# A change to a kernel

A Trainium2 kernel in raw Bass for eight cores. Each change is traced through the code before it is run; then its result is given, and at the end why.

## The inputs

The reference program's inputs, by name, type and shape, before any split over the cores:

~~~text
x: float32 [64, 64, 64, 32]
L0_conv_w1r: float32 [32, 32, 16, 16, 16]
L0_conv_w1i: float32 [32, 32, 16, 16, 16]
L0_conv_w2r: float32 [32, 32, 16, 16, 16]
L0_conv_w2i: float32 [32, 32, 16, 16, 16]
L0_conv_w3r: float32 [32, 32, 16, 16, 16]
L0_conv_w3i: float32 [32, 32, 16, 16, 16]
L0_conv_w4r: float32 [32, 32, 16, 16, 16]
L0_conv_w4i: float32 [32, 32, 16, 16, 16]
L1_conv_grid: float32 [12]
L1_conv_W: float32 [32, 8]
L2_conv_W: float32 [4, 3, 3, 32, 32]
L2_conv_b: float32 [4, 32]
L3_conv_W: float32 [32, 32, 32, 32]
~~~

## The kernel

This version passes the check below. Parts that the changes do not touch are left out, as marked.

~~~python
from contextlib import ExitStack
import concourse.bass as bass
from concourse import mybir
F32 = mybir.dt.float32
BF16 = mybir.dt.bfloat16
ALU = mybir.AluOpType
ACT = mybir.ActivationFunctionType
AX_X = mybir.AxisListType.X
D = H = W = 64
C = 32
G = 16
PAIR = 2
# ... lines 13 to 15 left out
OP = OWN // PAIR
PARTS = 2
PART_PAIRS = OP // PARTS
M = 16
KH = 2 * M
KHP = M + 1
KW = M
M3 = 32
# ... lines 24 to 26 left out
ROW = W * C
# ... lines 28 to 35 left out
    def sb(self, name, shape, dt=F32):
        return self.ctx.enter_context(self.nc.sbuf_tensor(f"{self.tag}_{name}", shape, dt, side=self.side))
    def ps(self, name, cols=512):
        return self.ctx.enter_context(self.nc.psum_tensor(f"{self.tag}_{name}", [128, cols], F32))
    def sem(self, name):
        return self.ctx.enter_context(self.nc.semaphore(f"{self.tag}_{name}"))
# ... lines 42 to 73 left out
        ins = dve.bn_stats(st.bn[:, g, :], x[:, g * 128:g * 128 + 128])
# ... lines 75 to 105 left out
        ins = pe.matmul(st.pv[:, d2 * 32:d2 * 32 + 32], st.var[:, d2, :],
                        st.sq[:, :, :].rearrange("p g c -> p (g c)"), start=True, stop=True)
# ... lines 108 to 132 left out
class Layer0:
    QUARTER = NP // 4
# ... lines 135 to 139 left out
        pl = Places(nc, ctx, "L0")
# ... lines 141 to 152 left out
    def read_back(self, eng, spectra_dram, lo, hi, cut=0, cuts=1):
# ... lines 154 to 156 left out
        rows = PAIR * (hi - lo)
        at, many = 0, 2 * rows
        eng.dma_start(self.modes[4 * at + quarter:4 * (at + many - 1) + quarter + 1:4, cut * width:(cut + 1) * width],
                      spectra_dram[quarter].rearrange("r d h k f -> (r d) (h k f)")
                      [at:at + many, cut * width:(cut + 1) * width]).then_inc(self.modes_in, 16)
        self.read += 1
    def read_few(self, eng, spectra_dram, lo, hi, ri, first, last, sem):
# ... lines 164 to 166 left out
        at = ri * D // 4 + PAIR * (lo % self.QUARTER)
        start = 4 * at + quarter
        dst = self.modes[start:start + 4 * (many - 1) + 1:4, :].rearrange("p (a f) -> p a f", a=4)
        src = spectra_dram[quarter].rearrange("r d h k f -> (r d) (h k f)")[at:at + many].rearrange("p (a f) -> p a f", a=4)
        eng.dma_start(dst[:, :, first * 256:last * 256], src[:, :, first * 256:last * 256]).then_inc(sem, 16)
    def place(self, half):
        if half < self.FIRST:
            return half, None, 1
        turn, slot = divmod(half - self.FIRST, self.RING)
# ... lines 176 to 187 left out
def phase_forward(nc, x, consts, spectra_dram, l0):
    with ExitStack() as ctx:
        pl = Places(nc, ctx, "A")
        BUFS = 5
        last, (once, turned) = l0.w_buf[l0.EARLY], l0.once
        X = [once[:, 0:ROW], once[:, ROW:2 * ROW], last[:, 0:ROW], last[:, ROW:2 * ROW], pl.sb("x4", [128, ROW])[:]]
        XN = [turned[:, p * ROW:(p + 1) * ROW] for p in range(2)]
        rows = [pl.sb(f"rows{p}", [128, G, 2, PAIR * KHP]) for p in range(2)]
# ... lines 196 to 206 left out
        s_h, s_rows, s_w, s_z = pl.sem("h"), pl.sem("rows"), pl.sem("w"), pl.sem("z")
# ... lines 208 to 212 left out
        PIECE_AT = {2 + 7 * i // 4: divmod(i, l0.PIECES) for i in range(l0.EARLY * l0.PIECES)}
        READ_AT = {hi + 4 + cut: (hi - l0.QUARTER, hi, cut) for hi in (8, 16, 24) for cut in range(4)}
        def store(eng, n, signs):
            p, (quarter, at) = n % ZBUFS, divmod(n, l0.QUARTER)
            eng.wait_ge(s_z, 2 * (n + 1))
            for sign in signs:
                for ri in range(2):
                    lo = sign * 64 + ri * 32
                    dst = spectra_dram[quarter, ri, at * PAIR:(at + 1) * PAIR, :, :, sign * 128:sign * 128 + 128]
# ... lines 222 to 271 left out
        def _(act):
            def keep_rows(n, b):
# ... lines 274 to 277 left out
                act.activation(rows[n % 2][:, lo:hi].rearrange("p g r n -> p (g r n)"),
                               P_h[b][:, 0:(hi - lo) * 2 * PAIR * KHP], ACT.Copy).then_inc(s_rows, 1)
# ... lines 280 to 375 left out
        def _(pe):
# ... lines 377 to 401 left out
            def over_w(n):
# ... lines 403 to 405 left out
                for half in range(2):
                    for ri in range(2):
                        ins = pe.matmul(P_z[n % 2][half][:, 0:8 * PAIR * KHP], fw[:, ri, :],
                                        rows[n % 2][:, half * 8:half * 8 + 8, ri], start=(ri == 0), stop=(ri == 1))
# ... lines 410 to 422 left out
def phase_depth(nc, l0, keep, spectra_dram, images_dram):
    with ExitStack() as ctx:
        pl = Places(nc, ctx, "B")
        TILES, HALVES = 2 * KW, 4 * KW
        READS = l0.read
        T = pl.sb("t", [128, KH, C])
        SZ = [pl.sb(f"sz{p}", [128, 4, 8, 4, 2, 8]) for p in range(2)]
        cross = pl.sb("cross", [128, 128, 8])
        R = [pl.sb(f"r{p}", [128, 4, 2, C]) for p in range(2)]
        Y = [(pl, Places(nc, ctx, "B", side="right"))[p].sb(f"y{p}", [128, 2, 4, 4, C]) for p in range(2)]
# ... lines 433 to 444 left out
        def store_images(eng, g, groups):
            eng.wait_ge(s_y, 8 * g + 8)
            for kg in groups:
                eng.dma_start(dst[g, kg], Y[g % 2][kg * 32:kg * 32 + 2 * OWN].rearrange("p h k w o -> p h k (w o)")
                              ).then_inc(y_out[g % 2], 16)
        def operands(eng, copy, share, kw):
# ... lines 451 to 455 left out
            for k4 in (share, 2 + share):
                for rq in range(4):
                    role, q = divmod(rq, 2)
# ... lines 459 to 462 left out
        def _(sp):
# ... lines 464 to 468 left out
            for u in range(l0.FIRST, HALVES):
                before = l0.place(u)[1]
                sp.wait_ge(s_mm, before + 1)
# ... lines 472 to 474 left out
                if before > l0.RING:
# ... lines 476 to 493 left out
        def _(act):
            def copy(dst, src):
                return act.activation(dst, src, ACT.Copy)
            def keep_rows(t):
                kw, hh = divmod(t, 2)
# ... lines 499 to 543 left out
        def _(pe):
# ... lines 545 to 554 left out
            def products(t, half):
                u = 2 * t + half
                kw, hh = divmod(t, 2)
# ... lines 558 to 564 left out
                for k2 in range(2):
                    for s in range(2):
                        at = k2 * 512 + s * 256
                        for kg in range(4):
                            ins = pe.matmul(P_m[half][kg * 32:kg * 32 + 32, at:at + 256],
                                            SZ[kw % 2][:, 2 * half + k2, hh * 4 + kg, 2 * s:2 * s + 2]
                                            .rearrange("p r q b -> p (r q b)"), w[:, k2, kg, s],
                                            start=True, stop=True, tile_position=(0, kg * 32))
# ... lines 573 to 590 left out
class LayerConstants:
    KG = KNOTS // 4
    def __init__(self, nc, ctx, while_made, consts, params):
        pl, tmp = Places(nc, ctx, "K", side="right"), Places(nc, while_made, "M", side="right")
        KG = self.KG
# ... lines 596 to 601 left out
        self.SG = pl.sb("sg", [128, 16, (H + 2) * PAIR], BF16)
        self.WC = pl.sb("wc", [128, 3, 6, C], BF16)
# ... lines 604 to 607 left out
        self.CA, self.CB = pl.sb("ca", [128, KG, C]), pl.sb("cb", [128, KG, C])
# ... lines 609 to 611 left out
        self.BT, self.pick = tmp.sb("bt", [128, C]), tmp.sb("pick", [128, C])
        self.both = tmp.sb("both", [128, G])
        self.bias4 = tmp.sb("bias4", [128, 4 * C])
        self.wsp = tmp.sb("wsp", [128, BASES])
        self.w4, self.wsum = tmp.sb("w4", [128, 4 * 9, C]), tmp.sb("wsum", [128, 9 * C])
# ... lines 617 to 622 left out
    def loads(self):
        grid, spline_w, conv_w, conv_b = self.params
        jobs = [(self.gk[:], grid.rearrange("(o k) -> o k", o=1).broadcast_to([128, KNOTS]), self.s_param),
                (self.bias4[:], conv_b.rearrange("m c -> (m c)").rearrange("(o k) -> o k", o=1).broadcast_to([128, 4 * C]),
                 self.s_param)]
        jobs.append((self.w4[0:C], conv_w.rearrange("m a b c o -> c (m a b) o"), self.s_taps))
        for g in range(4):
            jobs.append((self.wsp[g * C:g * C + C], spline_w, self.s_param))
        for dst, name in ((self.gh, "gh0"), (self.gw, "gw0"), (self.fh, "fh3"), (self.fw, "fw3"), (self.ident, "ident"),
                          (self.gavg, "gavg"), (self.gsum, "gsum"), (self.avg, "avg"), (self.var, "var"), (self.dc, "dc3")):
            jobs.append((dst[:], self.consts[name], self.s_const))
        return jobs
    def spread_taps(self, eng):
        eng.wait_ge(self.s_taps, 16)
        for g in range(1, 4):
            eng.dma_start(self.w4[g * C:g * C + C], self.w4[0:C]).then_inc(self.s_param, 16)
# ... lines 639 to 641 left out
    def make(self, dve, tile):
# ... lines 643 to 647 left out
        elif tile == 13:
            self.conv_bias(dve)
        elif tile == 17:
            self.knot_products(dve)
        elif tile == 20:
            self.spline_pieces(dve)
        elif tile == 23:
            self.spline_middle(dve)
        elif tile == 26:
# ... lines 657 to 661 left out
    def conv_taps(self, dve):
# ... lines 663 to 667 left out
        for g in range(4):
            rows = slice(g * C, g * C + C)
            for dw in range(3):
                ins = dve.tensor_copy(self.WC[rows, :, g + 2 - dw, :], taps[rows, :, dw, :])
# ... lines 672 to 674 left out
    def own_channel(self, dve, to):
        for g in range(4):
            rows = slice(g * C, g * C + C)
            self.link(dve, dve.tensor_tensor(self.pick[rows], self.BT[rows], self.ident[rows, rows], ALU.mult))
# ... lines 679 to 714 left out
    def spline_weights(self, dve):
        mid = self.gk[:, MID:MID + 1]
        for k in range(4):
            rows, knots = slice(k * C, k * C + C), slice(k * self.KG, (k + 1) * self.KG)
            self.link(dve, dve.tensor_scalar(self.rel[rows], self.gk[rows, knots], mid[rows], None, ALU.subtract))
            self.link(dve, dve.tensor_scalar(self.far[rows], self.rel[rows], -1.0 if k < 2 else 1.0, None, ALU.mult))
            for g in range(self.KG):
                knot = k * self.KG + g
                self.link(dve, dve.tensor_scalar(self.CB[rows, g], self.ident[rows, rows], self.coef[rows, knot:knot + 1],
                                                 1.0 if k < 2 else -1.0, ALU.mult, ALU.mult))
                self.link(dve, dve.tensor_scalar(self.CA[rows, g], self.ident[rows, rows], self.coef[rows, knot:knot + 1],
                                                 self.far[rows, g:g + 1], ALU.mult, ALU.mult))
        self.link(dve, dve.tensor_scalar(self.low[:], self.rel[:], 0.0, None, ALU.min))
        self.link(dve, dve.tensor_scalar(self.high[:], self.rel[:], 0.0, None, ALU.max))
        self.link(dve, dve.tensor_scalar(self.shut[:], self.rel[:], -1.0, None, ALU.mult))
def phase_images(nc, x, keep, conv3_w, images_dram, spectra3_dram, mixed_dram, out):
    with ExitStack() as ctx:
        pl = Places(nc, ctx, "C")
        KG = keep.KG
        gh, gw, fh, fw, ident, gavg, gsum = keep.gh, keep.gw, keep.fh, keep.fw, keep.ident, keep.gavg, keep.gsum
        SG, WC, CA, CB, apart = keep.SG, keep.WC, keep.CA, keep.CB, keep.apart
        low, high, shut, dc = keep.low, keep.high, keep.shut, keep.dc
# ... lines 737 to 744 stand in the diff
        QK = [pl.sb(f"square{b}", [128, ROW])[:] for b in range(4)]
        X3 = [pl.sb(f"x3{i}", [128, ROW]) for i in range(OP)]
        hw = pl.sb("rows", [128, 4 * 512])
        Z = [pl.sb(f"z{p}", [128, G, PAIR * M3]) for p in range(2)]
        PA = [pl.ps(f"pa{k}") for k in range(3)]
        PB = [pl.ps(f"pb{k}") for k in range(2)]
        PF, PU = pl.ps("pf"), pl.ps("pu")
        P_s = pl.ps("pstat")
        st = RowStats(pl, P_s, keep.avg, keep.var)
        bn1 = pl.sb("bn1", [128, PAIR, 12])
        ms1 = pl.sb("ms1", [128, PAIR])
        vr1 = pl.sb("vr1", [128, PAIR])
# ... lines 757 to 772 left out
        ring = pl.sem("ring")
        free = [pl.sem(f"free{k}") for k in range(2)]
# ... lines 775 to 779 left out
        s_dev1, s_middle, s_lines = pl.sem("dev1s"), pl.sem("middles"), pl.sem("lines")
        first_in, first_pool = [[pl.sem(f"{name}{b}") for b in range(4)] for name in ("first_in", "first_pool")]
        sp_in, pool_in = [pl.sem(f"sp_in{h}") for h in range(2)], [pl.sem(f"pool_in{h}") for h in range(2)]
        s_w, s_q = pl.sem("ws"), pl.sem("qs")
        s_sum, s_sumu, s_ub = pl.sem("sums"), pl.sem("sums_u"), pl.sem("ubs")
        s_x2, s_pm2, s_mean2, s_sg, s_bar = pl.sem("x2s"), pl.sem("pm2s"), pl.sem("mean2s"), pl.sem("sgs"), pl.sem("bars")
        s_t = pl.sem("turned_back")
        s_cv = pl.sem("cv")
        s_x3 = pl.sem("x3s")
        xv = x.rearrange("(n d) h w c -> n h d (w c)", d=PAIR)
        outv = out.rearrange("(n d) h w c -> n h d (w c)", d=PAIR)
        TURNS, GROUPS = M3 // 4, M3 // 8
# ... lines 792 to 798 stand in the diff
        H3, BK = [[PB[0], PB[1]], [PU, P_s]], [*PA, PF]
        gw3 = pl.sb("gw3", [128, 128])
        s_h3, s_ai3, s_ai3_dve = pl.sem("h3"), pl.sem("ai3"), pl.sem("ai3_dve")
        w3_in = [pl.sem(f"w3_in{e}") for e in range(2)]
        xd_in = [pl.sem(f"xd_in{u}") for u in range(GROUPS)]
# ... lines 804 to 813 stand in the diff
        def last(i):
            return i == OP - 1
        def end(i):
            return i >= OP - 2
        assert OP == 4
        TAKEN = [("back0", 0, 2), ("turn", 0, 4), ("back0", 1, 2), ("turn", 1, 4)]
        for i in range(OP):
            if not end(i):
                TAKEN.append(("back0", i + 2, 2))
            if not first(i):
                TAKEN.append(("rows3", i - 1, 4))
# ... lines 825 to 842 stand in the diff
        def block_use(kind, i, b):
            return 4 * BLOCKS.index((kind, i)) + b
        def block_bank(kind, i, b):
            return PA[block_use(kind, i, b) % 3]
        def block_free(eng, kind, i, b):
            before = block_use(kind, i, b) - 3
            if before >= 0:
                (was, n), c = BLOCKS[before // 4], before % 4
                eng.wait_ge(s_x1 if was == "x1" else s_x3, 4 * n + c + 1)
        def squared(eng, i, n):
            eng.wait_ge(s_q, TILES * i + n + 1)
        def clamped(eng, i, half):
            eng.wait_ge(s_w, TILES * i + TILES // 2 * (half + 1))
        def copied(eng, i, b):
# ... lines 857 to 859 left out
            elif b % 2 == 0:
                eng.wait_ge(sp_in[b // 2], 16 * ON_SP * i)
                eng.wait_ge(pool_in[b // 2], 16 * (16 - ON_SP) * i)
        def copies(eng, i, lo, hi, at, cols, sem):
            for k, w4 in [divmod(n, 4) for n in range(lo, hi)]:
                eng.dma_start(TT[k * C:k * C + C, w4, at:at + cols], XT[i % 3][w4 * C:w4 * C + C, at:at + cols]
                              ).then_inc(sem, 16)
        def load_images(eng, i, images):
            for d2 in images:
                eng.dma_start(IM[i % 2][d2 * 64:d2 * 64 + 64], images_dram[i * PAIR + d2].rearrange("r k f -> (r k) f")
                              ).then_inc(im_in[i % 2], 16)
        def store_z(eng, i, p, channels):
            for l in range(2):
                k, before, use = bank_of("spectra3", i, l)
                eng.wait_ge(free[k], before + 1)
            for c2 in channels:
                for ri in range(2):
                    lo = c2 * 64 + ri * 32
                    at = i % PART_PAIRS * PAIR * M3
                    eng.dma_start(spectra3_dram[i // PART_PAIRS, :, :, c2, ri, at:at + PAIR * M3],
                                  Z[p][lo:lo + 32]).then_inc(z_out[p], 16)
        def load_spectra3(eng, e, u, turns, bands):
            for p in range(2):
                eng.wait_ge(z_out[p], 64 * (e + 1))
# ... lines 884 to 898 stand in the diff
            at = i % PART_PAIRS * PAIR
            for d2 in images:
                for ri in range(2):
                    eng.dma_start(IM3[i][d2 * 64 + ri * 32:d2 * 64 + ri * 32 + 32].rearrange("p (k n) -> p k n", k=4),
                                  mixed_dram[i // PART_PAIRS, :, :, ri, at + d2]).then_inc(im3_in[i], 16)
        def rows3_part(i, b2, d2):
            return AI3[i % 2][:, 8 * b2:8 * b2 + 8].rearrange("q g (h d) -> q (g h) d", d=PAIR)[:, :, d2]
        def rows3_kept(eng, i, b2):
            done = 4 * i + 2 * b2 + 2
            if i > PART_PAIRS:
                done -= 2
            elif i == PART_PAIRS:
# ... lines 911 to 913 left out
        def store_out(eng, i):
            eng.wait_ge(s_y3, 4 * i + 4)
            eng.dma_start(outv[i], Y3[i]).then_inc(y3_out, 16)
        @block.sync
        def _(sp):
            def load(i):
                if later(i):
                    sp.wait_ge(ring, bank_of("turn", i - 2, 3)[2])
# ... lines 922 to 928 left out
            def load_weights3(e):
                clamped(sp, OP - 1, e)
                sp.dma_start(TT[:, :, e * 1024:e * 1024 + 1024],
                             conv3_w[e * TURNS // 2:(e + 1) * TURNS // 2].rearrange("t p f -> p t f")).then_inc(w3_in[e], 16)
# ... lines 933 to 950 left out
            sp.dma_start(gw3[:], keep.consts["gw3"]).then_inc(table3_in, 16)
            load_weights3(0)
            sp.wait_ge(s_clear, 3)
            load_spectra3(sp, 0, 0, 6, range(4))
            load_weights3(1)
            sp.wait_ge(s_clear, 4)
            load_spectra3(sp, 0, 3, 2, range(4))
            store_z(sp, 2, 0, (0, 1))
            store_mixed(sp, 0, range(4))
            sp.wait_ge(s_sum, TILES * OP)
            load_mixed(sp, 0, (0, 1))
# ... lines 962 to 968 stand in the diff
            load_mixed(sp, 3, (0, 1))
            for i in range(1, OP):
                store_out(sp, i)
            sp.wait_ge(y3_out, 16 * OP)
        @block.gpsimd
        def _(pool):
            pool.memset(st.mhalf[:, :, :], -0.5).then_inc(st.s_mh, 1)
            pool.wait_ge(st.s_mh, 1)
            def channel_root(i):
                pool.wait_ge(s_ve1, i + 1)
                if not first(i):
# ... lines 980 to 986 left out
            def clear(u):
                if u < 2:
                    pool.wait_ge(ring, bank_of("turn", OP - 2 + u, 3)[2])
                elif u == 2:
                    pool.wait_ge(s_t, 4 * (OP - 1))
                    pool.wait_ge(s_sg, 2 * OP - 2)
# ... lines 993 to 999 left out
            for i in range(OP):
                if not last(i):
# ... lines 1002 to 1010 left out
        def _(act):
            def rows_back(i):
                for l in range(2):
                    k, before, use = bank_of("back0", i, l)
                    act.wait_ge(ring, use)
                    if l == 0 and not first(i):
                        act.wait_ge(s_y, 4 * i)
                    act.activation(AI[:, :, :, l], PB[k][:, :].rearrange("q (g h) -> q g h", g=8),
                                   ACT.Copy).then_inc(free[k], 1)
            def turned(i, blocks):
                for b in blocks:
                    k, before, use = bank_of("turn", i, b)
                    act.wait_ge(ring, use)
                    if b == 0 and i >= 3:
                        act.wait_ge(s_t, 4 * (i - 2))
                        act.wait_ge(s_sg, 2 * i - 4)
                    act.activation(XT[i % 3][:, b * 512:b * 512 + 512], PB[k][:, :], ACT.Copy).then_inc(free[k], 1)
            def rows3(i, parts):
                for l in parts:
                    k, before, use = bank_of("rows3", i, l)
                    act.wait_ge(ring, use)
                    if l == 0 and not first(i):
                        act.wait_ge(ring, bank_of("spectra3", i - 1, 1)[2])
                    act.activation(hw[:, l * 512:l * 512 + 512], PB[k][:, :], ACT.Copy).then_inc(free[k], 1)
            def after_conv(i, blocks):
                for b in blocks:
                    act.wait_ge(s_cv, 4 * i + b + 1)
                    act.activation(X3[i][:].rearrange("q (c w) -> q w c", w=W)[:, 16 * b:16 * b + 16],
                                   block_bank("x3", i, b)[:, :].rearrange("q (w c) -> q w c", c=C), ACT.Copy).then_inc(s_x3, 1)
            def square(i, n):
                if n >= 4 or not first(i):
# ... lines 1042 to 1060 stand in the diff
                    if b2 == 0 and i >= 2:
                        act.wait_ge(s_py3, 4 * (i - 1))
                    for d2 in range(1 if i == PART_PAIRS else PAIR):
                        act.activation(rows3_part(i, b2, d2), H3[b2][d2][:, :], ACT.Copy).then_inc(s_ai3, 1)
            load_images(act, 0, (1,))
            rows_back(0)
            turned(0, (0, 1, 2, 3))
            rows_back(1)
            act.wait_ge(s_tn, 2)
            copies(act, 0, 6, 11, 0, 512, first_in[0])
            turned(1, (0, 1, 2, 3))
            for i in range(OP):
                for n in range(TILES):
                    square(i, n)
                    if n == 3 and not end(i):
                        rows_back(i + 2)
                    if n in (5, 6, 7) and not first(i):
                        after_conv(i - 1, {5: (0,), 6: (1, 2), 7: (3,)}[n])
                    if n in (9, 10) and not first(i):
                        rows3(i - 1, {9: (0, 1), 10: (2, 3)}[n])
                    if n == 11 and not end(i):
# ... lines 1082 to 1098 stand in the diff
            for i in range(PART_PAIRS, OP):
                rows3_back(i)
        @block.vector
        def _(dve):
            def add_x1(i, blocks):
                if blocks[0] == 0:
                    dve.wait_ge(x_in[i % 2], 16 * (i // 2 + 1))
                xg = X[i % 2].rearrange("q (w o g) -> q g w o", o=4, g=8)
                for b in blocks:
                    dve.wait_ge(s_y, 4 * i + b + 1)
                    part = xg[:, 2 * b:2 * b + 2]
                    dve.tensor_tensor(part, block_bank("x1", i, b)[:, :].rearrange("q (g w o) -> q g w o", g=2, o=4), part,
                                      ALU.add).then_inc(s_x1, 1)
            def normalise(i):
                xi = XT[i % 3].rearrange("q (w h d) -> q d w h", h=H, d=PAIR)
                for half in range(2):
                    for b in (2 * half, 2 * half + 1):
                        k, before, use = bank_of("turn", i, b)
                        dve.wait_ge(free[k], before + 1)
# ... lines 1118 to 1123 left out
            def deviations(i):
# ... lines 1125 to 1131 left out
                dve.scalar_tensor_tensor(dd1[:], dv1[:], float(H * W // 16), dv1[:], ALU.mult,
# ... lines 1133 to 1140 left out
            def scale_in(i):
# ... lines 1142 to 1147 left out
                xi = XT[i % 3].rearrange("q (w h d) -> q d w h", h=H, d=PAIR)
# ... lines 1149 to 1153 left out
            def spectra(i):
# ... lines 1155 to 1161 left out
                for l in range(2):
                    k, before, use = bank_of("spectra3", i, l)
                    dve.wait_ge(ring, use)
                    dve.tensor_tensor(Z[p][:, l * 8:l * 8 + 8].rearrange("q g (d h) -> q g d h", d=PAIR),
                                      PB[k][:, :].rearrange("q (g d h) -> q g d h", g=8, d=PAIR),
                                      st.rstd[p][:, :, l * 8:l * 8 + 8].rearrange("q d g -> q g d").unsqueeze(3)
                                      .broadcast_to([128, 8, PAIR, M3]), ALU.mult).then_inc(free[k], 1)
# ... lines 1169 to 1176 left out
            def add_spline(i, b):
# ... lines 1178 to 1180 left out
                xi = XT[i % 3][:, b * 512:b * 512 + 512].rearrange("q (w h d) -> q d w h", h=H, d=PAIR)
                ui, fi = [t[:, :].rearrange("q (w h d) -> q d w h", h=H, d=PAIR) for t in (PU, PF)]
                ub = UB[:].rearrange("q d (w h) -> q d w h", h=H)
# ... lines 1184 to 1192 left out
            def signs(i):
# ... lines 1194 to 1200 left out
                for d2 in range(PAIR):
                    dve.tensor_scalar(SG[:, :, PAIR:PAIR + PAIR * H].rearrange("q w (h d) -> q d w h", d=PAIR)[:, d2],
                                      XT[i % 3].rearrange("q (w h d) -> q d w h", h=H, d=PAIR)[:, d2],
                                      bar[:, d2:d2 + 1], 0.5, ALU.is_ge, ALU.subtract).then_inc(s_sg, 1)
# ... lines 1205 to 1215 left out
            for i in range(OP):
                if not first(i):
                    add_spline(i - 1, 3)
                if not last(i):
# ... lines 1220 to 1222 left out
                if not last(i):
# ... lines 1224 to 1227 left out
                if not last(i):
# ... lines 1229 to 1231 left out
                if not last(i):
# ... lines 1233 to 1247 left out
                    add_x1(i + 2, (3,))
                add_spline(i, 2)
                if not first(i):
                    row_stats_end(dve, st, i - 1, (i - 1) % 2)
                if not last(i):
                    for n in range(3):
                        clamp(i + 1, n)
                if not first(i):
                    spectra(i - 1)
            add_spline(OP - 1, 3)
            signs(OP - 1)
            back_stats(OP - 1)
# ... lines 1260 to 1266 stand in the diff
                    dve.wait_ge(s_y3, 4 * (i - 1))
                if i == PART_PAIRS:
                    dve.wait_ge(s_py3, 4 * (i - 1))
                    for b2 in range(2):
                        dve.wait_ge(s_h3, 4 * i + 2 * b2 + 2)
                        dve.tensor_copy(rows3_part(i, b2, 1), H3[b2][1][:, :]).then_inc(s_ai3_dve, 1)
                for b in range(4):
                    dve.wait_ge(s_py3, 4 * i + b + 1)
                    dve.tensor_tensor(yg[:, 4 * b:4 * b + 4],
                                      BK[b][:, :].rearrange("q (g w o) -> q g w o", g=4, o=2),
                                      xg[:, 4 * b:4 * b + 4], ALU.add).then_inc(s_y3, 1)
        @block.tensor
        def _(pe):
            def back0(i):
                pe.wait_ge(im_in[i % 2], 32 * (i // 2 + 1))
                for l in range(2):
                    k, before, use = bank_of("back0", i, l)
                    if before:
                        pe.wait_ge(free[k], before)
                for g in range(8):
                    for ri in range(2):
                        for d2 in range(PAIR):
                            rows = slice(d2 * 64, d2 * 64 + 64)
                            ins = pe.matmul(PB[d2][ri * 64:ri * 64 + 64, g * 64:g * 64 + 64], IM[i % 2][rows, g::8],
                                            gh[rows, ri * 64:ri * 64 + 64], start=True, stop=True,
                                            tile_position=(d2 * 64, ri * 64))
                            if g == 7 and ri == 1:
                                ins.then_inc(ring, 1)
            def back0_w(i, blocks):
                if blocks[0] == 0:
                    for l in range(2):
                        k, before, use = bank_of("back0", i, l)
                        pe.wait_ge(free[k], before + 1)
                for b in blocks:
                    block_free(pe, "x1", i, b)
                    for half in range(2):
                        ins = pe.matmul(block_bank("x1", i, b)[:, half * 256:half * 256 + 256],
                                        AI[:, 2 * b + half].rearrange("q h d -> q (h d)"), gw[:, :], start=True, stop=True)
                    ins.then_inc(s_y, 1)
            def turn(i, blocks):
                if blocks[0] == 0:
                    pe.wait_ge(s_x1, 4 * i + 4)
                for b in blocks:
                    k, before, use = bank_of("turn", i, b)
                    if before:
                        pe.wait_ge(free[k], before)
                    for n in range(4):
                        at = (4 * b + n) * 128
                        ins = pe.transpose(PB[k][:, n * 128:n * 128 + 128], X[i % 2][:, at:at + 128], ident[:, :])
                    ins.then_inc(ring, 1)
# ... lines 1317 to 1324 left out
            def conv(i, b):
                if b == 0:
                    pe.wait_ge(s_sg, 2 * i + 2)
                lo, bank = b * 512, block_bank("x3", i, b)
                blocks = range(max(4 * b - 1, 0), min(4 * b + 5, 16))
                for blk in blocks:
                    c0 = max((4 * blk - 1) * C, lo)
                    c1 = min((4 * blk + 5) * C, lo + 512)
                    off = (4 * blk - 1) * C
                    for dh in range(3):
                        ins = pe.matmul(bank[:, c0 - lo:c1 - lo], SG[:, blk, PAIR * dh:PAIR * dh + 128],
# ... lines 1336 to 1338 left out
            def forward3(i, parts):
                if parts[0] == 0:
                    pe.wait_ge(s_x3, 4 * i + 4)
                for l in parts:
                    k, before, use = bank_of("rows3", i, l)
                    pe.wait_ge(free[k], before)
                    for n in range(8):
                        at = (8 * l + n) * W
                        for ri in range(2):
                            ins = pe.matmul(PB[k][ri * 64:ri * 64 + 64, n * 64:n * 64 + 64], X3[i][:, at:at + W],
                                            fh[:, ri * 64:ri * 64 + 64], start=True, stop=True, tile_position=(0, ri * 64))
                    ins.then_inc(ring, 1)
            def forward3_w(i, l):
                k, before, use = bank_of("spectra3", i, l)
                pe.wait_ge(free[k], before)
                for m in range(2):
                    row_bank, emptied, _ = bank_of("rows3", i, 2 * l + m)
                    pe.wait_ge(free[row_bank], emptied + 1)
                pe.wait_ge(st.s_own, i + 1)
                hv = hw[:].rearrange("q (g c n) -> q c g n", g=G, c=2)
                for c2 in range(2):
                    pe.matmul(PB[k][c2 * 64:c2 * 64 + 64, :], fw[:, :], hv[:, c2, l * 8:l * 8 + 8],
                              start=True, stop=False, skip_group_check=True, tile_position=(0, c2 * 64))
                pe.matmul(PB[k][:, 0:512:M3], dc[:, :], st.own[:, l * 8:l * 8 + 8].rearrange("q g d -> q (g d)"),
                          start=False, stop=True, skip_group_check=True).then_inc(ring, 1)
            def turn_back(i, b):
                pe.wait_ge(s_x2, 8 * i + 2 * b + 2)
                block_free(pe, "x3", i, b)
                for n in range(4):
                    at = (4 * b + n) * 128
                    ins = pe.matmul(block_bank("x3", i, b)[:, n * 128:n * 128 + 128], XT[i % 3][:, at:at + 128], ident[:, :],
                                    start=(n == 0), stop=False, is_transpose=True, skip_group_check=True)
                ins.then_inc(s_t, 1)
            def add_up(i, n):
# ... lines 1373 to 1376 left out
                for w4 in range(4):
                    ins = pe.matmul(PU[w4 * C:w4 * C + C, :], CB[:, g], QK[n % 4][:, w4 * 512:w4 * 512 + 512],
                                    start=(g == 0), stop=(g == KG - 1), tile_position=(0, w4 * C))
                if g == KG - 1:
                    ins.then_inc(s_sumu, 1)
                if g == 0 and (n > 0 or not first(i)):
                    pe.wait_ge(s_x2, 8 * i + 2 * b)
                for w4 in range(4):
                    ins = pe.matmul(PF[w4 * C:w4 * C + C, :], CA[:, g], QK[n % 4][:, w4 * 512:w4 * 512 + 512],
                                    start=(g == 0), stop=(g == KG - 1), tile_position=(0, w4 * C))
                ins.then_inc(s_sum, 1)
# ... lines 1388 to 1409 stand in the diff
                    pe.wait_ge(im3_in[i], 64)
                if i >= 1:
                    rows3_kept(pe, i - 1, b2)
                elif b2 == 0:
                    for l in range(2):
                        k, before, use = bank_of("spectra3", OP - 1, l)
                        pe.wait_ge(free[k], before + 1)
                else:
                    pe.wait_ge(s_ub, 8 * OP)
                    pe.wait_ge(st.s_vr, OP)
                for g in range(8):
                    for ri in range(2):
                        for d2 in range(PAIR):
                            rows, part = slice(d2 * 64, d2 * 64 + 64), slice(ri * 64, ri * 64 + 64)
                            ins = pe.matmul(H3[b2][d2][part, g * 64:g * 64 + 64], IM3[i][rows, 8 * b2 + g::16],
                                            gh[rows, part], start=True, stop=True, tile_position=(d2 * 64, ri * 64))
                            if g == 7 and ri == 1:
                                ins.then_inc(s_h3, 1)
            def over_w3(i, b):
                rows3_kept(pe, i, b // 2)
                if i == 0:
# ... lines 1431 to 1437 stand in the diff
                    ins = pe.matmul(BK[b][:, g * 128:g * 128 + 128], AI3[i % 2][:, 4 * b + g], gw3[:, :],
                                    start=True, stop=True)
                ins.then_inc(s_py3, 1)
            back0(0)
            back0_w(0, (0, 1, 2, 3))
            turn(0, (0, 1, 2, 3))
            back0(1)
            mean1_tensor(0)
            variance1_tensor(0)
            back0_w(1, (0, 1, 2, 3))
            turn(1, (0, 1, 2, 3))
            back0(2)
            for i in range(OP):
                for n in range(TILES):
# ... lines 1452 to 1456 left out
                    if n == 1 and not last(i):
# ... lines 1458 to 1461 left out
                    if n == 2 and not last(i):
# ... lines 1463 to 1465 left out
                    if n == 3 and not first(i):
                        conv(i - 1, 1)
                        conv(i - 1, 2)
                    if n == 4 and not first(i):
                        turn_back(i - 1, 3)
                        conv(i - 1, 3)
                    if n in (5, 6, 7) and not end(i):
                        back0_w(i + 2, {5: (0, 1), 6: (2,), 7: (3,)}[n])
                    if n in (6, 7) and not first(i):
                        forward3(i - 1, {6: (0, 1), 7: (2, 3)}[n])
                    if n == 8 and not first(i):
# ... lines 1477 to 1484 stand in the diff
                        for l in range(2):
                            forward3_w(i - 1, l)
                    if n == 11:
                        turn_back(i, 0)
# ... lines 1489 to 1496 stand in the diff
            conv(OP - 1, 3)
            forward3(OP - 1, (0, 1, 2, 3))
            row_mean_tensor(pe, st, OP - 1)
            forward3_w(OP - 1, 0)
            row_variance_tensor(pe, st, OP - 1)
            forward3_w(OP - 1, 1)
            pe.wait_ge(table3_in, 48)
            for i in range(MIX_AFTER):
                for b2 in range(2):
# ... lines 1506 to 1513 stand in the diff
                for b in range(4):
                    over_w3(i, b)
            over_h3(PART_PAIRS, 0)
            over_h3(PART_PAIRS, 1)
            for b2 in range(2):
                for b in (2 * b2, 2 * b2 + 1):
                    over_w3(PART_PAIRS, b)
                over_h3(OP - 1, b2)
            for b in range(4):
                over_w3(OP - 1, b)
def tables():
# ... lines 1525 to 1549 left out
    quarter, at, part = np.meshgrid(np.arange(4), np.arange(D // 4), np.arange(2), indexing="ij")
    out["fd0"] = np.zeros((128, 128))
    out["fd0"][4 * (D // 4 * part + at) + quarter] = depth[part * D + quarter * (D // 4) + at]
# ... lines 1553 to 1558 left out
    k3 = np.arange(M3)
    c3, s3 = cis(k3, n, H)
# ... lines 1561 to 1563 left out
    weight = np.where(k3 == 0, 1.0, 2.0)[:, None] / (H * W)
    order = k3.reshape(M3 // 4, 4).T.reshape(-1)
# ... lines 1566 to 1568 left out
    out["var"] = np.stack([np.repeat((np.arange(128) % 2 == d)[:, None], 128, 1) / (H * W * 2.0)
# ... lines 1570 to 1573 left out
    out["gsum"] = same / (H * W * 2.0)
    out["ident"] = np.eye(128)
    out["dc3"] = np.zeros((128, 128))
    out["dc3"][:, 0::64] = -H * W / 128 * (H * W * 2.0)
    out["diag8"] = (np.arange(128)[:, None] % 8 == np.arange(8)[None, :]).astype(float)
    return {k: np.ascontiguousarray(v, dtype=np.float32) for k, v in out.items()}
def build(nc, args, consts, out):
# ... lines 1581 to 1583 left out
    images = scratch("images", [OWN, 2, KH, KW * C])
    spectra3 = scratch("spectra3", [PARTS, M3, G, 2, 2, PART_PAIRS * PAIR * M3])
    mixed = scratch("mixed", [PARTS, M3, 4, 2, PART_PAIRS * PAIR, M3 // 4 * C])
    params = (args["L1_conv_grid"], args["L1_conv_W"], args["L2_conv_W"], args["L2_conv_b"])
    with ExitStack() as kept:
# ... lines 1589 to 1594 left out
        phase_images(nc, args["x_own"], keep, args["L3_conv_W"], images, spectra3, mixed, out)
_WHOLE = ["x", "L1_conv_grid", "L1_conv_W", "L2_conv_W", "L2_conv_b"]
def weight_tiles(inputs):
    import numpy as np
    tiles = np.empty((KW, 2, 2, 2, 2, 2, 2, G // 2, 2, 4, 2, C, M // 2), np.float32)
    for n in range(4):
        dh, hh = divmod(n, 2)
        for role, part in enumerate("ri"):
# ... lines 1603 to 1605 left out
            w = w.reshape(2, G // 2, 2, C, 2, M // 2, 4, 2, 2, KW)
            tiles[:, hh, :, :, role, :, :, :, :, :, dh] = w.transpose(9, 7, 4, 0, 2, 1, 8, 6, 3, 5)
    return tiles.reshape(4 * KW, 128, 4096)
def kernel(**inputs):
# ... lines 1610 to 1620 left out
    args["L3_conv_W"] = shared("L3_conv_W", "in_L3_conv_W", np.ascontiguousarray(
        np.asarray(inputs["L3_conv_W"]).reshape(M3, M3 // 4, 4, C, C).transpose(1, 2, 3, 0, 4).reshape(M3 // 4, 128, M3 * C)))
    args["x_own"] = nc.dram_tensor("in_x_own", (OWN, H, W, C), F32, kind="ExternalInput").ap()
# ... lines 1624 to 1628 left out
    out = nc.dram_tensor("out_y", (OWN, H, W, C), F32, kind="ExternalOutput").ap()
    build(nc, args, consts, out)
    in_maps = []
    for core in range(CORES):
        own = slice(core * OWN, core * OWN + OWN)
        in_maps.append({**arrays, "in_x_own": np.ascontiguousarray(arrays["in_x"][own]),
# ... lines 1635 to 1637 left out
~~~

## The check

Each version is built for the chip and then run in the instruction-level simulator with its race detector on. The run must end, and the outputs must be finite and agree with the reference within bounds. A version can fail by a data race, a semaphore race, a deadlock, NaN or inf, wrong values, a read of memory that it has not written, or a refusal by the build. The simulator fills memory that was never written with NaN and refuses most reads of bytes that still belong to an earlier tile. The race detector takes semaphore waits and drains, with what follows from them, as order. Queue order serves between TensorE's matmuls and transposes, except in the row-tile case below; on another engine it does not order a compute instruction's write after an earlier compute instruction's read, whatever the distance. It also counts as data races, when nothing orders them, two engines on one PSUM bank and 32-partition quadrant, reads included; two matmuls from different row tiles of one tiling mode into one bank and quadrant; and two Pool instructions in which different Q7 cores both read or both write the same 16 partitions, the cores being counted from each operand's start partition. A wait on an engine's compute instruction covers its earlier compute instructions. Most reads of SBUF or PSUM bytes last written under another tensor's name are refused, padding included.

## Change 1, to the kernel above

~~~diff
--- before.py
+++ after.py
@@ -737,8 +737,9 @@
         mid, f0, slope0 = keep.gk[:, MID:MID + 1], keep.f0, keep.slope0
         four = pl.sb("four", [128, 4, ROW])
         X = [four[:, p] for p in range(2)]
-        IM = [pl.sb(f"im{p}", [128, 512]) for p in range(2)]
-        AI = pl.sb("ai", [128, 8, H, PAIR])
+        early = pl.sb("early", [128, ROW])
+        IM = [early[:, p * 512:p * 512 + 512] for p in range(2)]
+        AI = early[:, 1024:ROW].rearrange("q (g h d) -> q g h d", g=8, d=PAIR)
         XT = [pl.sb(f"xt{p}", [128, ROW])[:] for p in range(2)] + [four[:, 2]]
         TT = pl.sb("copies", [128, 4, ROW])
         WK = [four[:, 3]] + [pl.sb(f"wk{b}", [128, ROW])[:] for b in (1, 2)]
@@ -792,7 +793,8 @@
         MIX_AFTER = 1
         XD = four[:].rearrange("p u f -> p (u f)").rearrange("p (t k n h) -> p t k n h", t=TURNS, k=4, h=M3)
         WD = [TT[:, t % 4, t // 4 * 1024:t // 4 * 1024 + 1024].rearrange("p (h o) -> p h o", h=M3) for t in range(TURNS)]
-        GS = [XT[1 - e].rearrange("p (s t o) -> p s t o", t=TURNS, o=C) for e in range(PARTS)]
+        GS = [[tile.rearrange("p (s t o) -> p s t o", t=TURNS, o=C) for tile in tiles]
+              for tiles in ((XT[1], early[:]), (XT[0], hw[:]))]
         IM3 = [QK[i // 2][:, i % 2 * M3 * C:(i % 2 + 1) * M3 * C] for i in range(OP)]
         Y3 = [QK[2], QK[3], X3[0][:], X3[1][:]]
         AI3 = [WK[1 + p].rearrange("p (g n) -> p g n", g=16) for p in range(2)]
@@ -804,10 +806,10 @@
         mixed_out = [pl.sem(f"mixed_out{e}") for e in range(PARTS)]
         im3_in = [pl.sem(f"im3_in{i}") for i in range(OP)]
         y3_out, s_clear, table3_in = pl.sem("y3_out"), pl.sem("clear"), pl.sem("table3_in")
-        s_mix, s_mixed = pl.sem("mix"), pl.sem("mixed")
+        s_mix, s_mixed, s_mixed_dve = pl.sem("mix"), pl.sem("mixed"), pl.sem("mixed_dve")
         s_py3, s_y3 = pl.sem("py3"), pl.sem("y3")
         src3 = spectra3_dram.rearrange("e (t k) g c r f -> e k (g c) t (r f)", k=4)
-        dst3 = mixed_dram.rearrange("e (s j) k r d n -> e j (k r d) s n", j=4)
+        dst3 = mixed_dram.rearrange("e (x s j) k r d n -> e x j (k r d) s n", x=2, j=2)
         block = ctx.enter_context(nc.Block())
         def first(i):
             return i == 0
@@ -825,18 +827,21 @@
             if not end(i):
                 TAKEN.append(("turn", i + 2, 4))
             if last(i):
-                TAKEN.append(("mix3", 0, 2))
+                TAKEN.append(("mix3", 0, 4))
             if not first(i):
                 TAKEN.append(("spectra3", i - 1, 2))
-        TAKEN += [("mix3", 2, 2), ("rows3", OP - 1, 4), ("spectra3", OP - 1, 2)]
+        TAKEN += [("mix3", 4, 4), ("rows3", OP - 1, 4), ("spectra3", OP - 1, 2)]
         TURN_OF = {(what, i): sum(t[2] for t in TAKEN[:at]) for at, (what, i, _) in enumerate(TAKEN)}
         def bank_of(what, i, l):
             n = TURN_OF[what, i] + l
             return n % 2, n // 2, n + 1
-        def mix3_use(u):
-            return bank_of("mix3", u // 2 * 2, u % 2)
-        def mix3_bank(e, u):
-            return BK[u] if e else PB[mix3_use(u)[0]]
+        def mix3_use(t):
+            return bank_of("mix3", t // 4 * 4, t % 4)
+        def mix3_bank(e, t):
+            return BK[t % 4] if e else PB[mix3_use(t)[0]]
+        def mix3_kept(eng, t):
+            eng.wait_ge(s_mixed, t + 1)
+            eng.wait_ge(s_mixed_dve, t + 1)
         TILES = 4 * KG
         ON_SP = 10
         BLOCKS = [("x1", 0), ("x1", 1), ("x1", 2), ("x3", 0), ("x1", 3), ("x3", 1), ("x3", 2), ("x3", 3)]
@@ -884,15 +889,17 @@
             for k in bands:
                 eng.dma_start(XD[k * C:k * C + C, 2 * u:2 * u + turns, k].rearrange("q t n h -> q t (n h)"),
                               src3[e, k][:, 2 * u:2 * u + turns]).then_inc(xd_in[u], 16)
+        def mixed_half(e, t, x):
+            return mix3_bank(e, t)[:, :].rearrange("q (s x o) -> q x s o", x=2, o=C)[:, x]
         def store_mixed(eng, e, rows):
             if e == 0:
-                for u in (2, 3):
-                    k, before, use = mix3_use(u)
+                for t in (TURNS - 2, TURNS - 1):
+                    k, before, use = mix3_use(t)
                     eng.wait_ge(free[k], before + 1)
             else:
-                eng.wait_ge(s_mixed, GROUPS)
-            for j in rows:
-                eng.dma_start(dst3[e, j], GS[e][j * 32:j * 32 + 32].rearrange("q s t o -> q s (t o)")
+                mix3_kept(eng, TURNS - 1)
+            for x, j in [divmod(row, 2) for row in rows]:
+                eng.dma_start(dst3[e, x, j], GS[e][x][j * 64 + x:j * 64 + 64:2].rearrange("q s t o -> q s (t o)")
                               ).then_inc(mixed_out[e], 16)
         def load_mixed(eng, i, images):
             eng.wait_ge(mixed_out[i // PART_PAIRS], 16 * 4)
@@ -962,7 +969,7 @@
             store_z(sp, 3, 1, (0,))
             load_mixed(sp, 1, (0, 1))
             for u in (0, 2):
-                sp.wait_ge(ring, mix3_use(u + 1)[2])
+                sp.wait_ge(ring, mix3_use(2 * u + 3)[2])
                 load_spectra3(sp, 1, u, 4, (0, 1))
             store_mixed(sp, 1, (0, 1))
             load_mixed(sp, 2, (0,))
@@ -1042,19 +1049,19 @@
                     act.wait_ge(s_sum, TILES * i + n - 3)
                 act.wait_ge(s_w, TILES * i + n + 1)
                 act.activation(QK[n % 4], WK[n % 3], ACT.Square, bias=shut[:, n % KG:n % KG + 1]).then_inc(s_q, 1)
-            def keep_mixed(e, groups):
-                for u in groups:
-                    k, before, use = mix3_use(u)
+            def keep_mixed(e, turns):
+                for t in turns:
+                    k, before, use = mix3_use(t)
                     if e == 0:
                         act.wait_ge(ring, use)
                     else:
-                        act.wait_ge(s_mix, u + 1)
-                    if (e, u) == (1, 0):
+                        act.wait_ge(s_mix, t + 1)
+                    if (e, t) == (1, 0):
                         act.wait_ge(s_t, 4 * OP)
                         act.wait_ge(s_sg, 2 * OP)
-                    act.activation(GS[e][:, :, 2 * u:2 * u + 2].rearrange("q s t o -> q t s o"),
-                                   mix3_bank(e, u)[:, :].rearrange("q (t s o) -> q t s o", t=2, o=C),
-                                   ACT.Copy).then_inc(s_mixed if e else free[k], 1)
+                    for x in range(1 if e else 2):
+                        ins = act.activation(GS[e][x][:, :, t], mixed_half(e, t, x), ACT.Copy)
+                    ins.then_inc(s_mixed if e else free[k], 1)
             def rows3_back(i):
                 for b2 in range(2):
                     act.wait_ge(s_h3, 4 * i + 2 * b2 + 2)
@@ -1082,17 +1089,17 @@
                         turned(i + 2, (0, 1, 2, 3))
                     if n == 11 and last(i):
                         keep_mixed(0, (0, 1))
-            keep_mixed(0, (2, 3))
+            keep_mixed(0, range(2, TURNS))
             after_conv(OP - 1, (0, 1, 2, 3))
             rows3(OP - 1, (0, 1, 2, 3))
             store_z(act, OP - 1, 1, (1,))
             rows3_back(0)
             for u in (0, 2):
-                act.wait_ge(ring, mix3_use(u + 1)[2])
+                act.wait_ge(ring, mix3_use(2 * u + 3)[2])
                 load_spectra3(act, 1, u, 4, (2, 3))
-            keep_mixed(1, (0, 1))
+            keep_mixed(1, range(4))
             store_out(act, 0)
-            keep_mixed(1, (2, 3))
+            keep_mixed(1, range(4, TURNS))
             store_mixed(act, 1, (2, 3))
             rows3_back(1)
             load_mixed(act, 2, (1,))
@@ -1260,7 +1267,13 @@
             row_stats_middle(dve, st, OP - 1)
             row_stats_end(dve, st, OP - 1, 1)
             spectra(OP - 1)
+            def keep_mixed(t):
+                dve.wait_ge(s_mix, t + 1)
+                dve.tensor_copy(GS[1][1][:, :, t], mixed_half(1, t, 1)).then_inc(s_mixed_dve, 1)
             for i in range(OP):
+                if i == MIX_AFTER:
+                    for t in range(TURNS):
+                        keep_mixed(t)
                 xg = X3[i][:].rearrange("q (o g w) -> q g w o", o=2, g=16)
                 yg = Y3[i].rearrange("q (w o g) -> q g w o", o=2, g=16)
                 if i >= 2:
@@ -1388,22 +1401,23 @@
             def mean2_tensor(i):
                 pe.wait_ge(s_x2, 8 * i + 8)
                 pe.matmul(pm2, gsum[:, :], sum2[:].rearrange("q b d -> q (b d)"), start=True, stop=True).then_inc(s_pm2, 1)
-            def mix3(e, u):
-                if u % (GROUPS // 2) == 0:
-                    pe.wait_ge(w3_in[u // (GROUPS // 2)], 16)
-                if (e, u) in ((0, 0), (0, 3), (1, 0), (1, 2)):
-                    pe.wait_ge(xd_in[u], 128 if (e, u) == (1, 0) else 64)
-                bank = mix3_bank(e, u)
-                if e == 1:
-                    pe.wait_ge(s_y3, 4 * (MIX_AFTER - 1) + u + 1)
+            def mix3(e, t):
+                if t % (TURNS // 2) == 0:
+                    pe.wait_ge(w3_in[t // (TURNS // 2)], 16)
+                if (e, t) in ((0, 0), (0, 6), (1, 0), (1, 4)):
+                    pe.wait_ge(xd_in[t // 2], 128 if (e, t) == (1, 0) else 64)
+                bank = mix3_bank(e, t)
+                if e == 0:
+                    pe.wait_ge(free[mix3_use(t)[0]], mix3_use(t)[1])
+                elif t < 4:
+                    pe.wait_ge(s_y3, 4 * (MIX_AFTER - 1) + t + 1)
                 else:
-                    pe.wait_ge(free[mix3_use(u)[0]], mix3_use(u)[1])
-                for t in range(2):
-                    for h in range(M3):
-                        at, row = (t * TURNS + h // 4) * C, h % 4 * 32
-                        ins = pe.matmul(bank[row:row + 32, at:at + C],
-                                        XD[:, 2 * u + t].rearrange("q k n h -> q (k n) h")[:, :, h], WD[2 * u + t][:, h],
-                                        start=True, stop=True, tile_position=(0, row))
+                    mix3_kept(pe, t - 4)
+                rows = XD[:, t].rearrange("q k n h -> q (k n h)")
+                for h in range(M3 // 2):
+                    at, half = h // 2 * 2 * C, h % 2 * 64
+                    ins = pe.matmul(bank[half:half + 64, at:at + 2 * C], rows[:, h::M3 // 2], WD[t][:, h::M3 // 2],
+                                    start=True, stop=True, tile_position=(0, half))
                 ins.then_inc(s_mix if e else ring, 1)
             def over_h3(i, b2):
                 if b2 == 0:
@@ -1431,7 +1445,7 @@
                     pe.wait_ge(s_x3, 4 * OP)
                     pe.wait_ge(s_x2, 8 * OP)
                 elif i == MIX_AFTER:
-                    pe.wait_ge(s_mixed, b + 1)
+                    mix3_kept(pe, 4 + b)
                 else:
                     pe.wait_ge(s_y3, 4 * (i - 1) + b + 1)
                 for g in range(4):
@@ -1477,8 +1491,9 @@
                         row_mean_tensor(pe, st, i - 1)
                     if n in (8, 9) and not end(i):
                         turn(i + 2, {8: (0, 1), 9: (2, 3)}[n])
-                    if n in (8, 9) and last(i):
+                    if n in (8, 10) and last(i):
                         mix3(0, n - 8)
+                        mix3(0, n - 7)
                     if n == 9 and not first(i):
                         row_variance_tensor(pe, st, i - 1)
                     if n == 10 and not first(i):
@@ -1489,8 +1504,8 @@
             turn_back(OP - 1, 1)
             turn_back(OP - 1, 2)
             mean2_tensor(OP - 1)
-            mix3(0, 2)
-            mix3(0, 3)
+            for t in range(4, TURNS):
+                mix3(0, t)
             for b in range(3):
                 conv(OP - 1, b)
             turn_back(OP - 1, 3)
@@ -1506,8 +1521,8 @@
                     over_h3(i, b2)
                 for b in range(4):
                     over_w3(i, b)
-            for u in range(GROUPS):
-                mix3(1, u)
+            for t in range(TURNS):
+                mix3(1, t)
             for i in range(MIX_AFTER, PART_PAIRS):
                 for b2 in range(2):
                     over_h3(i, b2)
~~~

### Trace

**Step 1. The hunks in order.**
- Buffers: `im0`, `im1` and `ai` become slices of one tensor `early` [128, 2048].
- `GS`: each part gets two tiles, (`XT[1]`, `early`) and (`XT[0]`, `hw`).
- Semaphores and DRAM: `s_mixed_dve` is new, and `dst3` splits M3 as (x s j).
- `TAKEN`: mix3 takes 4+4 turns. `mix3_use` and `mix3_bank` go by turn t, and `mix3_kept` waits on two semaphores.
- `mixed_half` is new, and `store_mixed` uses partition step 2.
- The waits of the second `load_spectra3` go to `mix3_use(2 * u + 3)`.
- ACT `keep_mixed` goes by turn: both halves for e=0, half 0 for e=1. DVE gets its own `keep_mixed` for half 1 of e=1.
- `mix3` issues 16 matmuls of 64x64 per turn, and its waits change.
- `over_w3` at `MIX_AFTER` waits on `mix3_kept(pe, 4 + b)`.
- The PE calls to `mix3` move to n = 8 and 10, then four after the loop and eight for e=1.

**Step 2. Is `early` laid out and ordered properly?** `IM[0]` is columns 0..511, `IM[1]` 512..1023, and `AI` 1024..2047 = 8·64·2. The bytes equal the old sum (2048+2048+4096 = 8192). ACT first writes `GS[0][1]` in `keep_mixed(0, (0, 1))` at i=3, n=11, after `act.wait_ge(ring, use)` for mix3 turn 0. On PE that matmul follows `back0(3)` and `back0_w(3)`, the last readers of `IM` and `AI`. PE reached them only after the image DMAs' `im_in` and ACT's `free`. The order holds.

**Step 3. Index arithmetic of `mix3`.** `XD[:, t]` flattened is (k 4, n 8, h 32) = 1024 columns. `rows[:, h::16]` gives 64 columns, number m = 2·(kn)+x, true h = h+16x. `WD[t][:, h::16]` is [128, 2, 32], for h and h+16. The output is 64 partitions by 64 columns.
- h=0: partitions 0..63, columns 0..63.
- h=7: partitions 64..127, columns 192..255.
- h=15: partitions 64..127, columns 448..511.

All 128x512 are written. Useful blocks have row parity x and column half x. `store_mixed` takes partitions `j * 64 + x : j * 64 + 64 : 2`, 32 of them, in order kn, and s = h//2. So true h = 16x+2s+j, which is the `(x s j)` split of `dst3`. The trailing size is 8·32 = 256 = `M3 // 4 * C`. The values are placed rightly.

**Step 4. Are the operands legal?** Each output is 64 partitions at 0 or 64 with `tile_position=(0, half)`, matching its start partition. It fits one bank. Every matmul has start and stop, so cleared written-bits harm no partial sum. All use one row tile. DVE `tensor_copy` reads fp32 PSUM and writes SBUF, [128, 8, 32] on both sides. Nothing is refused here.

**Step 5. The turns on PB.** At i=3 `TAKEN` has rows3 2 (4), mix3 0 (4), spectra3 2 (2). PE issues `forward3(2)` at n=6,7, turns 0,1 at n=8, turns 2,3 at n=10, then `forward3_w(2)`. The order agrees. Could n=10 hang? Turn 2 waits for ACT to free turn 0 at ACT's n=11, after `square(3, 11)`. That needs `s_sum` of 36+8 = 44, i.e. tiles 0..7, with PE already past them if `add_up` runs early in its iteration (those lines are left out). It also needs clamp 11. The clamp placement is left out too, but tile 11 needs only the release by square 8, and `spectra(2)` comes last in DVE's iteration. `forward3_w(2, 0)` then waits for turn 2 freed, which ACT does in `keep_mixed(0, range(2, TURNS))` without needing PE further. Turns 4..7 alternate with ACT, which comes to `after_conv(3)` only afterwards; PE's conv also follows. No cycle appears in the printed lines.

**Step 6. DMA counts.** Part 0: `xd_in[0]` reaches 64 for turns 0..5, and `xd_in[3]` 64 for 6,7, waited at t=0 and t=6. Part 1: `xd_in[0]` reaches 128 and `xd_in[2]` 64, waited at t=0 and t=4. The reloads of turns 0..3 wait for turn 3's ring count, and those of 4..7 for turn 7's. `mixed_out[e]` receives 4·16 = 64 either way. These agree.

**Step 7. `hw` and `XT[0]` as destinations for part 1.** DVE writes `hw` after `s_mix` ≥ 1. The incrementing matmul follows `forward3_w(3, 1)`, the last reader of `hw`, on PE. ACT writes `XT[0]` after `s_t` ≥ 16 and `s_sg` ≥ 8. Both destinations are free, and `store_mixed` waits on both counters at 8.

**Step 8. Who reads the PSUM banks of part 1, and when?** `mix3_bank(1, t)` is `BK[t % 4]`. ACT, for t=0: `act.wait_ge(s_mix, 1)`, then `act.activation(GS[e][x][:, :, t], mixed_half(e, t, x), ACT.Copy)` with x=0. This reads `PA[0]` on partitions 0..127, columns 64s..64s+31. DVE, for t=0: `dve.wait_ge(s_mix, t + 1)`, then `tensor_copy(GS[1][1][:, :, t], mixed_half(1, t, 1))`. This reads `PA[0]` on partitions 0..127, columns 64s+32..64s+63. Bytes are disjoint, but the bank and all four quadrants are the same. The Trainium skill's PSUM page says any two engines on one bank and quadrant collide, reads against reads and disjoint columns included.

Does some wait order the two? ACT waits on `s_mix`, plus `s_t` and `s_sg` at t=0. DVE waits on `s_mix` only. `s_mixed` and `s_mixed_dve` are waited on by `mix3_kept`, whose callers are PE and the storing queues. For t=4, PE waits for both reads of t=0, then one increment releases both engines again. Middle turn t=5 on `PA[1]` and last turn t=7 on `PF` follow the same pattern. Neither engine ever waits for the other's read of the same turn, so every one of the eight turns has an unordered pair.

**Step 9. Remaining places.** For e=0 ACT alone reads both halves, so no pair arises there. PE rewrites `BK[t % 4]` for t≥4 after `mix3_kept(pe, t - 4)`, and `over_w3(1, b)` after `mix3_kept(pe, 4 + b)`. Those hand-overs are ordered. For t<4, `s_y3` ≥ t+1 covers DVE's read of the bank. ACT's `store_out(act, 0)` needs `s_y3` ≥ 4, reached before DVE's i=1 branch, so nothing hangs.

**Step 10. Weighing.** Layout, values, turn order and counts hold as far as printed. The clamp and `add_up` placement leaves a small doubt about a hang. The step 8 fault rests on printed lines only: ACT and DVE read one bank and all quadrants after the same semaphore, with no edge between them in any schedule. The forecast is a PSUM bank conflict reported as a data race in the part 1 mixing, first at t=0.

Verdict before the run: it fails with a data race (chance of passing: 4 in 100).

### Result

The version failed with a data race.

~~~text
PsumBankConflict: PSUM bank conflict (core 0): Activation READ(C_pa0) and the earlier DVE READ(C_pa0) both use PSUM bank 0, partitions 0-31, and nothing orders them: the earlier instruction is DVE instruction #1575 and engine Activation is only synchronized with DVE instructions through #1571.
Prior Instruction I-7637 : DVE TensorCopy wait:S[C_mix]>=1 out=[dt.float32@C_rows_set:[[2048, 128], [256, 8], [1, 32]]] in=[dt.float32@C_pa0_set+32:[[512, 128], [64, 8], [1, 32]]]  update:S[C_mixed_dve]++1
Current Instruction I-6984 : ACT Activation wait:S[C_sgs]>=8 out=[dt.float32@C_xt0_set:[[2048, 128], [256, 8], [1, 32]]] in=[dt.float32@C_pa0_set:[[512, 128], [64, 8], [1, 32]], 0, 1, 0] func=ActivationFunctionType.Copy  update:S[C_mixed]++1
~~~

## Trying a fix

Step 8 found this: ACT I-6984 reads `C_pa0` at offset 0 and DVE I-7637 at offset 32, both turn 0, ordered by nothing. If both engines go on reading the same quadrants of the bank of every turn, a repair must order the reads in all eight turns; DVE waiting for `s_mixed` at `t + 1` keeps both engines copying.

~~~diff
--- before.py
+++ after.py
@@ -1270,4 +1270,5 @@
             def keep_mixed(t):
                 dve.wait_ge(s_mix, t + 1)
+                dve.wait_ge(s_mixed, t + 1)
                 dve.tensor_copy(GS[1][1][:, :, t], mixed_half(1, t, 1)).then_inc(s_mixed_dve, 1)
             for i in range(OP):
~~~

ACT's read of turn t now precedes DVE's read of it. PE refills that bank only after both counters, so ACT's read of turn t + 4 follows DVE's read of turn t; neighbouring turns use other banks. The new risk is a cycle, but ACT needs only PE, earlier `s_y3` counts and DVE's earlier turns. A second fault, later in part 1 or in the output phase, could still show; that doubt is small. Chance of passing: 88 in 100.

The patched version passed the check.

The run confirms that the added wait orders the two reads in part 1 and hangs nothing in the simulator; the patched version was not run on a chip. The patch cures the fault and keeps both engines copying. It gives up DVE's freedom to read a turn beside ACT or ahead of it, while ACT may still read the next turn during DVE's read. The forecast's "ACT needs only PE, earlier `s_y3` counts and DVE's earlier turns" is too narrow: at t=0 ACT also waits for `s_sg`, which DVE raises in `signs`.

## Why change 1 failed

The deciding rule comes from the Trainium skill's PSUM page: two engines may not use one bank and quadrant at once, reads and disjoint columns included. Before the change, ACT alone read the mixing results, and PE's `over_w3` at `MIX_AFTER` refilled the banks of part 1 only after `s_mixed`.

A chip would be harmed if the reads overlap: the same page measured such pairs raising the error, mostly with wrong data.

The trace in hindsight. Step 8 decided it, with the bank, columns and waits that the message shows. Step 5 is false in one phrase, "Turns 4..7 alternate with ACT". In `TAKEN`, `("spectra3", 2, 2)` stands between mix3 turns 3 and 4. Turns 4 and 5 therefore wait for banks that DVE's `spectra(2)` frees; only 6 and 7 wait for ACT. Its "36+8 = 44" takes `TILES` as 12, which rests on the left-out `KNOTS`, and it named the placement of `add_up` and clamp as left out. The patched version keeps that PE order, so the doubt about a hang is settled for the simulator. No second fault was named, and none showed.

To carry over. When the emptying of one PSUM tile is split between ScalarE and VectorE, check that the two never read the same bank and quadrant without a wait between them. Disjoint columns do not separate them. A wait that orders one read after the other does, directly or through a third engine, and so does giving each engine its own banks or its own quadrants of a bank.
